# A change to a kernel

A Trainium2 kernel in Tile for eight cores. Each change is traced through the code before it is run; then its result is given, and at the end why.

## The inputs

From the reference program:

~~~python
kernel_name = 'mk_adj_ffn_d1_adj_r2_529861'
~~~

The reference program's inputs, by name, type and shape, before any split over the cores:

~~~text
x: bfloat16 [4096, 128]
adj: bfloat16 [4096, 4096]
L0_gnn_h0: bfloat16 [4096, 128]
L0_gnn_a: bfloat16 [256, 1]
L0_gnn_temp: bfloat16 [5]
L0_ffn_W_in: bfloat16 [128, 644]
L0_ffn_conv_w: bfloat16 [384, 4]
L0_ffn_conv_b: bfloat16 [384]
L0_ffn_dt_bias: bfloat16 [4]
L0_ffn_A_log: bfloat16 [4]
L0_ffn_D: bfloat16 [4]
L0_ffn_norm_w: bfloat16 [256]
L0_ffn_W_out: bfloat16 [256, 128]
L0_ffn_W_lin: bfloat16 [128, 128]
L0_ffn_b_lin: bfloat16 [128]
~~~

## The kernel

This version passes the check below.

~~~python
from concourse import mybir
import concourse.bass as bass
from concourse.replica_groups import get_cc_xor_peer_info
BF = mybir.dt.bfloat16
F32 = mybir.dt.float32
I32 = mybir.dt.int32
AF = mybir.ActivationFunctionType
OP = mybir.AluOpType
AX = mybir.AxisListType
GROUPS = [list(range(8))]
ALL = ("core_a", "core_b", "hbm")
KN = 10
SAFE = 8.0
FMAX = 33.0
W = 130
def input_shard_spec():
    return {
        "x": (ALL, None),
        "adj": (ALL, None),
        "L0_gnn_h0": (ALL, None),
    }
def bc(ap, axis, n):
    ap = ap.unsqueeze(axis)
    shape = list(ap.shape)
    shape[axis] = n
    return ap.broadcast_to(shape)
def kernel(tc, ins, outs):
    nc = tc.nc
    V, S, G, T = nc.vector, nc.scalar, nc.gpsimd, nc.tensor
    x_d, adj_d, h0_d = ins["x"][:, :], ins["adj"][:, :], ins["L0_gnn_h0"][:, :]
    a_d, temp_d = ins["L0_gnn_a"][:, :], ins["L0_gnn_temp"][:]
    out_d = outs[0][:, :]
    with tc.sbuf_pool(name="c", bufs=1) as cp, tc.sbuf_pool(name="w", bufs=2) as wp, \
            tc.psum_pool(name="ps", bufs=1) as pp, tc.manual_schedule():
        tiles = {}
        def sb(shape, dt, name):
            if name not in tiles:
                tiles[name] = cp.tile(shape, dt, name=name)
            return tiles[name]
        def ps(shape, dt, tag):
            return pp.tile(shape, dt, name=tag, tag=tag, bufs=2 if tag in ("sm", "tp") else 1)
        pid = V.partition_id()
        x_own = sb([128, 4, 128], BF, "x_own")
        nc.sync.dma_start(out=x_own[:], in_=x_d.rearrange("(t p) f -> p t f", p=128))
        a_sb = sb([128, 2], BF, "a_sb")
        nc.sync.dma_start(out=a_sb[:], in_=a_d.rearrange("(c p) o -> p (c o)", p=128))
        adjN = sb([128, 4, KN * 128], BF, "adjN")
        for cols in (slice(0, 512), slice(512, 1024)):
            nc.sync.dma_start(out=adjN[:, :, cols], in_=adj_d[:, cols].rearrange("(t p) c -> p t c", p=128))
        rows = sb([1, 16], BF, "rows")
        def row(lo, hi):
            return rows[0:1, lo:hi]
        nc.sync.dma_start(out=row(4, 9), in_=temp_d.unsqueeze(0))
        eps = sb([128, 1], F32, "eps")
        V.memset(eps[:], 1e-5)
        dummy = sb([128, 8], F32, "dummy")
        S.activation(dummy[:, 0:1], eps[:], AF.Abs_reciprocal_sqrt)
        ident = sb([128, 128], BF, "ident")
        V.memset(ident[:], 0.0)
        G.affine_select(out=ident[:], in_=ident[:], compare_op=OP.not_equal, fill=1.0, base=0,
                        pattern=[[-1, 128]], channel_multiplier=1)
        ones_bf = sb([128, 128], BF, "ones_bf")
        V.memset(ones_bf[:], 1.0)
        msg = sb([128, 4, W], BF, "msg")
        V.memset(msg[:, :, 128:130], 1.0)
        UX = sb([128, 32, 5, W], BF, "UX")
        V.memset(UX[:, :, 1:5, 128:130], 0.0)
        ones_f = sb([128, 128], F32, "ones_f")
        V.memset(ones_f[:], 1.0)
        ones_r = sb([1, 512], BF, "ones_r")
        V.memset(ones_r[:], 1.0)
        halos = sb([128, 9, 4], BF, "halos")
        V.memset(halos[:, 0, :], 0.0)
        zeros16 = sb([128, 16], F32, "zeros16")
        V.memset(zeros16[:], 0.0)
        asum = ps([128, 2], F32, "sm")
        ac = sb([128, 2], BF, "ac")
        tpx = ps([128, 4, 128], BF, "tp")
        xT = sb([128, 512], BF, "xT")
        f12 = ps([128, 4, 2], F32, "sm")
        st = sb([128, 4, 6], F32, "ln1_st")
        mv = sb([128, 4, 2], F32, "ln1_mv")
        rstd = sb([128, 4], F32, "ln1_rstd")
        f12s = sb([128, 2, 4], F32, "f12s")
        f2all = sb([128, 32], F32, "f2all")
        for t in range(4):
            T.transpose(tpx[:, t, :], x_own[:, t, :], ident[:])
        T.matmul(asum[:], ones_bf[:], a_sb[:], start=True, stop=True)
        S.copy(xT[:], tpx[:].rearrange("p t f -> p (t f)"))
        V.bn_stats(st[:, 0, :], x_own[:, 0, :])
        V.bn_stats(st[:, 1, :], x_own[:, 1, :])
        V.bn_stats(st[:, 2, :], x_own[:, 2, :])
        V.scalar_tensor_tensor(ac[:], asum[:], -1.0 / 128, a_sb[:], OP.mult, OP.add)
        V.bn_stats(st[:, 3, :], x_own[:, 3, :])
        for t in range(4):
            V.bn_aggr(mv[:, t, :], st[:, t, :])
        for t in range(4):
            T.matmul(f12[:, t, :], xT[:, t * 128:(t + 1) * 128], ac[:], start=True, stop=True)
        S.activation(rstd[:], mv[:, :, 1], AF.Abs_reciprocal_sqrt, bias=eps[:, 0:1])
        S.activation(dummy[:, 1:2], rstd[:, 0:1], AF.Exp)
        V.tensor_tensor(f12s[:, 1, :], f12[:, :, 1], rstd[:], OP.mult)
        V.tensor_tensor(f12s[:, 0, :], f12[:, :, 0], rstd[:], OP.mult)
        dst = UX[:, :, 0, :].rearrange("p (r t) f -> p r t f", r=8)
        with tc.collective(replica_groups=GROUPS, shared_outs=[f2all[:], dst], sems=2) as cc:
            recv, recv2 = cc.sems
            inc1 = cc.remote_dma_broadcast_einops(f2all[:].rearrange("p (r t) -> p r t", r=8), f12s[:, 1, :],
                                                  remote_sem=recv, repeat="R p t -> S p R t")
            nfc = sb([128, 4], F32, "nfc")
            fhl = sb([128, 2, 4], BF, "fhl")
            for t in range(4):
                V.tensor_scalar(msg[:, t, 0:128], x_own[:, t, :], mv[:, t, 0:1], rstd[:, t:t + 1], OP.subtract, OP.mult)
            V.tensor_scalar(nfc[:], f12s[:, 0, :], -FMAX, FMAX, OP.max, OP.min)
            V.tensor_scalar(nfc[:], nfc[:], -1.0, None, OP.mult)
            V.tensor_copy(fhl[:, 0, :], nfc[:])
            V.tensor_tensor(fhl[:, 1, :], nfc[:], fhl[:, 0, :], OP.subtract)
            inc2 = cc.remote_dma_broadcast_einops(dst, msg[:], remote_sem=recv2, repeat="R p t f -> S p R t f")
            cc.wait_inc(recv, inc1, acquire=[f2all[:]])
            cc.wait_inc(recv2, inc2, acquire=[dst])
        V.memset(adjN[:, :, 1024:1026], 0.0)
        nc.sync.dma_start(out=adjN[:, :, 1024:KN * 128], in_=adj_d[:, 1024:KN * 128].rearrange("(t p) c -> p t c", p=128))
        mT = sb([128, 32, 512], BF, "mT")
        lo = KN
        for n in (2, 4, 4, 4, 4, 2, 2):
            nc.sync.dma_start_transpose(out=mT[:, lo:lo + n, :], in_=adj_d[:, lo * 128:(lo + n) * 128])
            lo += n
        assert lo == 32
        h0 = sb([128, 4, 128], BF, "h0")
        w_in = sb([128, 644], BF, "w_in")
        w_out = sb([128, 2, 128], BF, "w_out")
        w_lin = sb([128, 128], BF, "w_lin")
        nc.sync.dma_start(out=h0[:], in_=h0_d.rearrange("(t p) f -> p t f", p=128))
        nc.sync.dma_start(out=w_in[:], in_=ins["L0_ffn_W_in"][:, :])
        wcb = sb([128, 384, 4], BF, "wcb")
        nc.sync.dma_start(out=wcb[:], in_=ins["L0_ffn_conv_w"][:, :].unsqueeze(0).broadcast_to([128, 384, 4]))
        alog = sb([128, 4], BF, "alog")
        nc.sync.dma_start(out=alog[:], in_=ins["L0_ffn_A_log"][:].unsqueeze(0).broadcast_to([128, 4]))
        cbn = sb([128, 5], BF, "cbn")
        nc.sync.dma_start(out=cbn[:, 0:3], in_=ins["L0_ffn_conv_b"][:].rearrange("(a p) -> p a", p=128))
        nc.sync.dma_start(out=cbn[:, 3:5], in_=ins["L0_ffn_norm_w"][:].rearrange("(a p) -> p a", p=128))
        nc.sync.dma_start(out=row(0, 4), in_=ins["L0_ffn_dt_bias"][:].unsqueeze(0))
        D4 = sb([128, 4], BF, "D4")
        nc.sync.dma_start(out=D4[:], in_=ins["L0_ffn_D"][:].unsqueeze(0).broadcast_to([128, 4]))
        bl = sb([128, 128], BF, "bl")
        nc.sync.dma_start(out=bl[:], in_=ins["L0_ffn_b_lin"][:].unsqueeze(0).broadcast_to([128, 128]))
        nc.sync.dma_start(out=w_out[:], in_=ins["L0_ffn_W_out"][:, :].rearrange("(a p) m -> p a m", p=128))
        nc.sync.dma_start(out=w_lin[:], in_=ins["L0_ffn_W_lin"][:, :])
        def transposed(p, tag):
            tp = ps([128, 2, 512], BF, tag)
            for j in range(2):
                for it in range(4):
                    T.transpose(tp[:, j, it * 128:(it + 1) * 128], adjN[:, it, (2 * p + j) * 128:(2 * p + j + 1) * 128], ident[:])
            return tp
        tps = {1: transposed(1, "tp"), 0: transposed(0, "tp")}
        nps1 = ps([128, 512], F32, "sm")
        for t in range(4):
            for k in range(2):
                T.matmul(nps1[:, t * 128:(t + 1) * 128], fhl[:, k, t:t + 1].broadcast_to([128, 128]), ident[:],
                         start=(k == 0), stop=(k == 1))
        for k in range(4):
            wu = ps([128, 512], F32, f"acc{k}")
            T.matmul(wu[:], ident[:], adjN[:, k, 0:512], start=True, stop=True)
        E = sb([128, 32], F32, "E")
        D = sb([128, 32], F32, "D")
        f2c = sb([128, 32], F32, "f2c")
        nf2 = sb([128, 32], F32, "nf2")
        R_bc = sb([128, 512], BF, "R_bc")
        nf1 = sb([128, 512], F32, "nf1")
        V.tensor_scalar(f2c[:], f2all[:], -FMAX, FMAX, OP.max, OP.min)
        V.tensor_scalar(nf2[:], f2c[:], -1.0, None, OP.mult)
        S.activation(E[:], f2c[:], AF.Exp, scale=0.8)
        S.activation(D[:], f2c[:], AF.Exp, scale=0.2)
        S.activation(R_bc[:], nps1[:], AF.Exp, scale=0.8)
        S.copy(mT[:, 2:4, :], tps[1][:])
        S.copy(nf1[:], nps1[:])
        tps[3] = transposed(3, "tp")
        tps[2] = transposed(2, "sm")
        S.copy(mT[:, 6:8, :], tps[3][:])
        asq = sb([128, 2], F32, "asq")
        asq1 = sb([128, 1], F32, "asq1")
        flag = sb([128, 1], I32, "flag")
        V.scalar_tensor_tensor(asq[:], a_sb[:], 1.0, a_sb[:], OP.mult, OP.mult, accum_out=asq1[:])
        cps = ps([128, 6], F32, "sm")
        T.matmul(cps[:, 0:5], ones_r[:, 0:128], row(4, 9), start=True, stop=True)
        T.matmul(cps[:, 5:6], ones_f[:], asq1[:], start=True, stop=True)
        tri_le = sb([128, 128], F32, "tri_le")
        G.affine_select(out=tri_le[:], in_=ones_f[:], compare_op=OP.is_ge, fill=0.0, base=0,
                        pattern=[[1, 128]], channel_multiplier=-1)
        ident2 = sb([128, 65], BF, "ident2")
        G.memset(ident2[:, 64:65], 1.0)
        G.tensor_tensor(ident2[:, 0:64], ident[:, 0:64], ident[:, 64:128], OP.add)
        tri_gt = sb([128, 128], F32, "tri_gt")
        G.affine_select(out=tri_gt[:], in_=ones_f[:], compare_op=OP.is_gt, fill=0.0, base=0,
                        pattern=[[-1, 128]], channel_multiplier=1)
        tab = sb([128, 8, 8], F32, "tab")
        G.affine_select(out=tab[:], in_=ones_f[:, 0:64].rearrange("p (r q) -> p r q", r=8), compare_op=OP.is_gt,
                        fill=0.0, base=0, pattern=[[1, 8], [-1, 8]], channel_multiplier=0)
        trib_le = sb([128, 128], BF, "trib_le")
        G.tensor_copy(trib_le[:], tri_le[:])
        trib_gt = sb([128, 128], BF, "trib_gt")
        G.tensor_copy(trib_gt[:], tri_gt[:])
        Hbd = sb([128, 3, 2, 128], BF, "Hbd")
        Pbd = sb([128, 2, 128], BF, "Pbd")
        G.memset(Hbd[:].rearrange("p a b c -> p (a b c)").bitcast(F32), 0.0)
        G.memset(Pbd[:].rearrange("p a b -> p (a b)").bitcast(F32), 0.0)
        accs = [None] * 4
        squares = {}
        batches = ((0, 1), (2, 3), (4,), (6, 5, 8, 7, 9, 10, 12, 11, 13, 14))
        SQ = (6, 5, 8, 7, 9, 10, 12, 13)
        tail = (30, 31)
        order = [2 * p + j for b in batches for p in b for j in range(2)] + list(tail)
        def product(it, j, part=(0, 1)):
            if accs[it] is None:
                accs[it] = ps([128, 2, 130], F32, f"acc{it}")
            if 0 in part:
                T.matmul(accs[it][:, 0, 0:129], UX[:, j, 1 + it, 0:128], UX[:, j, 0, 0:129], start=(j == order[0]), stop=False)
            if 2 in part:
                T.matmul(accs[it][:, 1, 64:65], squares[j // 2][:, j % 2, it * 128:(it + 1) * 128], ones_bf[:, 0:1],
                         start=False, stop=False)
            for b in range(2) if 1 in part else ():
                u = UX[:, j, 1 + it, 64 * b:64 * b + 64]
                T.matmul(accs[it][64 * b:64 * b + 64, 1, 0:64], u, u, start=False, stop=(j == order[-1]))
        def products(batch, parts=(0, 1)):
            for part in parts:
                for p in batch:
                    for j in range(2):
                        for it in range(4):
                            product(it, 2 * p + j, (part,))
        coe = sb([128, 5], F32, "coe")
        c0, c1, c2, c3 = [coe[:, i:i + 1] for i in range(4)]
        k_s = sb([128, 4], F32, "k_s")
        msk = sb([128, 8], F32, "msk")
        def gnn_scalars():
            G.tensor_scalar(coe[:], coe[:], 0.5, 0.5, OP.mult, OP.add)
            G.tensor_scalar(k_s[:, 0:1], c2, -1.0, 1.0, OP.mult, OP.add)
            G.tensor_scalar(k_s[:, 1:2], c1, -1.0, 1.0, OP.mult, OP.add)
            G.tensor_tensor(k_s[:, 2:3], k_s[:, 1:2], c0, OP.mult)
            G.tensor_tensor(k_s[:, 3:4], k_s[:, 1:2], k_s[:, 2:3], OP.subtract)
        def quad(t):
            return t.rearrange("p j (t f) -> p j t f", t=4)
        late = []
        for p, kind in ((1, "G"), (0, "P"), (3, "G"), (2, "P"), (5, "G"), (4, "P"), (7, "A"), (6, "V"), (9, "A"), (8, "V"),
                        (11, "G"), (10, "V"), (12, "V"), (13, "V"), (14, "V"), (15, "V")):
            tmp = wp.tile([128, 2, 512], BF, name="utmp2" if kind in "AG" else "utmp", bufs=3)
            rts = []
            for j in range(2):
                jj = slice(2 * p + j, 2 * p + j + 1)
                if kind == "A":
                    rts.append(wp.tile([128, 512], F32, name="rt", tag="t32"))
                    S.activation(rts[j][:], nf1[:], AF.Relu, bias=nf2[:, jj])
                else:
                    V.tensor_scalar(tmp[:, j, :], R_bc[:], E[:, jj], D[:, jj], OP.max, OP.mult)
            for j, rt in enumerate(rts):
                S.activation(tmp[:, j, :], rt[:], AF.Exp, scale=0.8, bias=f2c[:, 2 * p + j:2 * p + j + 1])
            if p == 4:
                products(batches[0], (0,))
                tps[4] = transposed(4, "tp")
                products(batches[0], (1,))
            if p == 7:
                S.activation(coe[:], cps[:, 0:5], AF.Tanh, scale=0.5)
            if p == 13:
                V.tensor_scalar(flag[:], cps[:, 5:6], SAFE, None, OP.is_le)
            def mask(p=p, kind=kind, tmp=tmp):
                (G if kind in "AG" else V).tensor_tensor(
                    UX[:, 2 * p:2 * p + 2, 1:5, 0:128], quad(tmp[:]),
                    quad(tps[p][:] if kind == "P" else mT[:, 2 * p:2 * p + 2, :]), OP.mult)
            if kind == "V":
                late.append(mask)
            else:
                mask()
            keep = 0 if kind != "V" or p in (6, 15) else 1 if p < 12 else 2
            while len(late) > keep:
                late.pop(0)()
        products(batches[1])
        products(batches[2])
        for p in SQ:
            sq = wp.tile([128, 2, 512], BF, name="usq", bufs=4)
            squares[p] = sq
            S.activation(quad(sq[:]), UX[:, 2 * p:2 * p + 2, 1:5, 0:128], AF.Square)
        for p, part in ((6, 0), (5, 0), (6, 2), (8, 0), (5, 2), (7, 0), (8, 2), (9, 0), (7, 2), (10, 0), (9, 2), (12, 0), (11, 0),
                        (11, 1), (10, 2), (13, 0), (12, 2), (14, 0)):
            products((p,), (part,))
        gnn_scalars()
        x1_dram = tc.dram_tile([512, 128], F32, name="x1d")
        base0 = sb([128, 4, 128], F32, "base0")
        def gnn_features(ng):
            zr = sb([128, 4], F32, "zr")
            g2 = sb([128, 4], F32, "g2")
            nz = sb([128, 4], F32, "nz")
            sv = sb([128, 4], F32, "sv")
            wv = sb([128, 4], F32, "wv")
            alpha = sb([128, 4], F32, "alpha")
            gj = sb([128, 4, 65], BF, "gj")
            fz = sb([128, 4, 128], F32, "fz")
            feat = sb([128, 4, 128], F32, "feat")
            clip = sb([128, 4, 128], F32, "clip")
            base = sb([128, 4, 128], F32, "base")
            featb = sb([128, 4, 128], BF, "featb")
            feats = [sb([128, 8, 128], BF, f"feats{it}") for it in range(4)]
            def steps(it):
                i1 = slice(it, it + 1)
                return (
                    lambda: V.reciprocal(zr[:, i1], accs[it][:, 0, 128:129]),
                    lambda: (V.scalar_tensor_tensor(gj[:, it, 0:ng], accs[it][:, 1, 0:ng], 1.0, ident2[:, 0:ng], OP.mult, OP.mult,
                                                    accum_out=g2[:, i1]),
                             S.activation(fz[:, it, :], accs[it][:, 0, 0:128], AF.Copy, scale=zr[:, i1])),
                    lambda: V.scalar_tensor_tensor(nz[:, i1], zr[:, i1], -0.5, zr[:, i1], OP.mult, OP.mult),
                    lambda: V.tensor_scalar(sv[:, i1], g2[:, i1], nz[:, i1], k_s[:, 0:1], OP.mult, OP.add),
                    lambda: V.scalar_tensor_tensor(feat[:, it, :], msg[:, it, 0:128], sv[:, i1], fz[:, it, :], OP.mult, OP.add),
                    lambda: V.tensor_scalar(clip[:, it, :], feat[:, it, :], -1e-6, 1e-6, OP.max, OP.min),
                    lambda: V.tensor_tensor(featb[:, it, :], feat[:, it, :], clip[:, it, :], OP.subtract))
            ops = sorted((k + 3 * it, it, k, f) for it in range(4) for k, f in enumerate(steps(it)))
            with tc.collective(replica_groups=GROUPS, shared_outs=[f[:] for f in feats], sems=4) as cc:
                incs = {}
                for _, it, k, f in ops:
                    f()
                    if k == 6:
                        incs[it] = cc.remote_dma_broadcast_einops(feats[it][:], featb[:, it, :], remote_sem=cc.sems[it],
                                                                  repeat="R p f -> S p R f")
                for it in range(4):
                    cc.wait_inc(cc.sems[it], incs[it], acquire=[feats[it][:]])
            V.scalar_tensor_tensor(base0[:], h0[:], k_s[:, 3:4], x_own[:], OP.mult, OP.add)
            V.tensor_scalar(wv[:], sv[:], k_s[:, 0:1], -1.0, OP.subtract, OP.mult)
            V.tensor_scalar(wv[:], wv[:], c1, k_s[:, 2:3], OP.mult, OP.add)
            V.tensor_scalar(alpha[:], wv[:], c3, c1, OP.mult, OP.subtract)
            V.scalar_tensor_tensor(alpha[:], alpha[:], -1.0, zr[:], OP.mult, OP.mult)
            for it in range(4):
                V.scalar_tensor_tensor(base[:, it, :], featb[:, it, :], wv[:, it:it + 1], base0[:, it, :], OP.mult, OP.add)
            return base, alpha, feats
        def keep_busy(src, n):
            wu = ps([128, 512], F32, "sm")
            for k in range(n):
                T.matmul(wu[:], src, R_bc[:], start=True, stop=True)
        wk = sb([128, 4, 384], BF, "wk")
        cbc = sb([128, 5], F32, "cbc")
        Dc = sb([128, 2], F32, "Dc")
        A_bc = sb([128, 16], F32, "A_bc")
        Dd = sb([128, 2, 128], BF, "Dd")
        wos = sb([128, 2, 128], BF, "wos")
        W2 = sb([128, 2, 128], BF, "W2")
        def weights():
            S.activation(A_bc[:].rearrange("p (c h) -> p c h", c=4), bc(alog[:], 1, 4), AF.Exp)
            S.activation(dummy[:, 2:3], eps[:], AF.Abs_reciprocal_sqrt)
            S.copy(cbc[:], cbn[:])
            for k in range(4):
                G.tensor_tensor(wk[:, k, :], wcb[:, :, k], w_in[:, 256:640], OP.mult)
            for par in range(2):
                sl = slice(64 * par, 64 * par + 64)
                G.tensor_copy(Dc[sl, :], D4[sl, par::2])
            for pr in range(2):
                G.tensor_scalar(Dd[:, pr, :], ident[:], Dc[:, pr:pr + 1], None, OP.mult)
            for _ in range(6):
                yield
            wtp = ps([128, 2, 128], BF, "sm")
            for a in range(2):
                T.transpose(wtp[:, a, :], w_out[:, a, :], ident[:])
            S.copy(wos[:], wtp[:])
            for _ in range(3):
                yield
            w2p = ps([128, 2, 128], F32, "tp")
            for a in range(2):
                T.matmul(w2p[:, a, :], wos[:, a, :], w_lin[:], start=True, stop=True)
            for a in range(2):
                S.activation(W2[:, a, :], w2p[:, a, :], AF.Copy, scale=cbc[:, 3 + a:4 + a])
        def gnn_output_and_ffn(base, alpha, feats, between=iter(())):
            x1 = sb([128, 4, 128], F32, "x1")
            xn2 = sb([128, 4, 128], BF, "xn2")
            xe = sb([128, 516], BF, "xe")
            st2 = sb([128, 4, 6], F32, "ln2_st")
            mv2 = sb([128, 4, 2], F32, "ln2_mv")
            rs2 = sb([128, 4], F32, "ln2_rstd")
            q = [ps([128, 128], F32, tag) for tag in ("acc0", "acc1", "acc2", "acc3")]
            for part in ((0,), (1,), (2, 3)):
                for it in range(4):
                    for t in part:
                        next(between, None)
                        for r in range(8):
                            T.matmul(q[it][:], UX[:, 4 * r + t, 1 + it, 0:128], feats[t][:, r, :],
                                     start=(t + r == 0), stop=(t + r == 10))
            tp2 = ps([128, 3, 128], BF, "tp")
            tp3 = ps([128, 128], BF, "tp")
            def x1_of(it):
                V.scalar_tensor_tensor(x1[:, it, :], q[it][:], alpha[:, it:it + 1], base[:, it, :], OP.mult, OP.add)
            def ln2_a(it, part=(0, 1, 2)):
                if 0 in part:
                    x1_of(it)
                if 1 in part:
                    V.bn_stats(st2[:, it, :], x1[:, it, :])
                if 2 in part:
                    V.bn_aggr(mv2[:, it, :], st2[:, it, :])
                    S.activation(rs2[:, it:it + 1], mv2[:, it, 1:2], AF.Abs_reciprocal_sqrt, bias=eps[:, 0:1])
            def ln2_b(it):
                V.tensor_scalar(xn2[:, it, :], x1[:, it, :], mv2[:, it, 0:1], rs2[:, it:it + 1], OP.subtract, OP.mult)
            ln2_a(0)
            ln2_a(1)
            ln2_b(0)
            x1_of(2)
            ln2_b(1)
            ln2_a(2, (1, 2))
            x1_of(3)
            ln2_a(3, (1, 2))
            ln2_b(2)
            S.activation(dummy[:, 5:6], eps[:], AF.Softplus)
            keep_busy(xn2[:, 0, :], 3)
            for it in range(3):
                T.transpose(tp2[:, it, :], xn2[:, it, :], ident[:])
            keep_busy(xn2[:, 0, :], 2)
            ln2_b(3)
            V.tensor_copy(xe[:, 4:388], tp2[:].rearrange("p t f -> p (t f)"))
            T.transpose(tp3[:], xn2[:, 3, :], ident[:])
            V.tensor_copy(xe[:, 388:516], tp3[:])
            dtp = ps([128, 4, 4], F32, "sm")
            T.matmul(dtp[:], ones_r[:, 0:128], bc(row(0, 4), 1, 4), start=True, stop=False)
            for c in range(3):
                T.matmul(dtp[:, c, :], xe[:, 4 + c * 128:132 + c * 128], w_in[:, 640:644], start=False, stop=False)
            with tc.collective(replica_groups=GROUPS, shared_outs=[halos[:]], sems=1) as cc:
                (recv,) = cc.sems
                inc = cc.remote_dma_broadcast_einops(halos[:, 1:9, :], xe[:, 512:516], remote_sem=recv, repeat="R p f -> S p R f")
                x1b = sb([128, 4, 128], F32, "x1b")
                G.tensor_tensor(x1b[:], x1[:], bc(bl[:], 1, 4), OP.add)
                cc.wait_inc(recv, inc, acquire=[halos[:]])
            x1p = sb([128, 2, 2, 128], F32, "x1p")
            nc.sync.dma_start(out=x1_dram[:, :].rearrange("(t p) f -> p t f", p=128), in_=x1b[:])
            nc.sync.dma_start(out=x1p[:], in_=x1_dram[:, :].rearrange("(h p u) f -> p h u f", h=2, u=2))
            T.matmul(dtp[:, 3, :], xe[:, 388:516], w_in[:, 640:644], start=False, stop=True)
            dt = sb([128, 16], F32, "dt")
            S.activation(dt[:], dtp[:].rearrange("p c h -> p (c h)"), AF.Softplus)
            S.activation(dummy[:, 3:4], dt[:, 0:1], AF.Silu)
            dA = sb([128, 16], F32, "dA")
            V.scalar_tensor_tensor(dA[:], dt[:], -1.0, A_bc[:], OP.mult, OP.mult)
            dAs = sb([128, 2, 16], BF, "dAs")
            V.tensor_copy(dAs[:, 0, :], dA[:])
            V.tensor_tensor(dAs[:, 1, :], dA[:], dAs[:, 0, :], OP.subtract)
            xs = sb([128, 5, 512], BF, "xs")
            hps = {}
            def conv(i, tag):
                hps[i] = ps([128, 512], F32, tag)
                lo = 4 if i == 2 else 0
                for k in range(4):
                    T.matmul(hps[i][:, lo:512], wk[:, k, i * 128:(i + 1) * 128], xe[:, lo + 1 + k:513 + k], start=(k == 0), stop=(k == 3))
            def zproj(i, tag):
                hps[i] = ps([128, 512], F32, tag)
                T.matmul(hps[i][:], w_in[:, (i - 3) * 128:(i - 2) * 128], xe[:, 4:516], start=True, stop=True)
            def silu(i):
                lo = 4 if i == 2 else 0
                if i < 3:
                    S.activation(xs[:, i, lo:512], hps[i][:, lo:512], AF.Silu, bias=cbc[:, i:i + 1])
                else:
                    S.activation(xs[:, i, :], hps[i][:], AF.Silu)
            conv(2, "acc0")
            cum = ps([128, 48], F32, "sm")
            for i, m in enumerate((trib_gt, trib_le, ones_bf)):
                for k in range(2):
                    T.matmul(cum[:, 16 * i:16 * i + 16], m[:], dAs[:, k, :], start=(k == 0), stop=(k == 1))
            V.tensor_copy(xe[:, 0:4], halos[:, bass.ds(pid, 1), :].rearrange("p o f -> p (o f)"))
            tdA = sb([128, 4, 4, 128], BF, "tdA")
            dAh = dAs[:, 0, :].rearrange("p (c h) -> p h c", c=4)
            def tdA_of(eng, h):
                eng.tensor_tensor(tdA[:, h], bc(trib_le[:], 1, 4), bc(dAh[:, h, :], 2, 128), OP.mult)
            for h in range(4):
                tdA_of(G, h)
            conv(0, "acc1")
            hp0 = ps([128, 4], F32, "sm")
            for k in range(4):
                T.matmul(hp0[:], wk[:, k, 256:384], xe[:, 1 + k:5 + k], start=(k == 0), stop=(k == 3))
            conv(1, "acc2")
            la = sb([128, 4], F32, "la")
            lmsg = sb([128, 2], F32, "lmsg")
            Lall = sb([128, 8, 2], F32, "Lall")
            V.tensor_reduce(la[:], cum[:, 32:48].rearrange("p (c h) -> p h c", c=4), AX.X, OP.add)
            for par in range(2):
                V.tensor_copy(lmsg[64 * par:64 * par + 64, :], la[64 * par:64 * par + 64, par::2])
            with tc.collective(replica_groups=GROUPS, shared_outs=[Lall[:]], sems=1) as cc:
                (recv,) = cc.sems
                inc = cc.remote_dma_broadcast_einops(Lall[:], lmsg[:], remote_sem=recv, repeat="R p f -> S p R f")
                cc.wait_inc(recv, inc, acquire=[Lall[:]])
            ecum = sb([128, 48], F32, "ecum")
            th = sb([128, 48], F32, "th")
            S.activation(th[:], cum[:], AF.Tanh, scale=0.5)
            V.tensor_scalar(ecum[:], th[:], -1.0, 1.0, OP.mult, OP.add)
            V.reciprocal(ecum[:], ecum[:])
            V.scalar_tensor_tensor(ecum[:], th[:], 1.0, ecum[:], OP.add, OP.mult)
            silu(2)
            S.activation(xs[:, 2, 0:4], hp0[:], AF.Silu, bias=cbc[:, 2:3])
            silu(0)
            silu(1)
            dk = sb([128, 28], F32, "dk")
            pf = sb([128, 16], F32, "pf")
            pc = sb([128, 8], F32, "pc")
            sfx = sb([128, 8], F32, "sfx")
            smsg = sb([128, 128], BF, "smsg")
            dec = ecum[:, 32:48]
            V.tensor_tensor(sfx[:, 4:8], dec[:, 8:12], dec[:, 12:16], OP.mult)
            V.tensor_copy(dk[:, 12:16], ecum[:, 12:16])
            V.tensor_tensor(sfx[:, 0:4], sfx[:, 4:8], dec[:, 4:8], OP.mult)
            V.tensor_tensor(dk[:, 8:12], ecum[:, 8:12], dec[:, 12:16], OP.mult)
            V.tensor_tensor(dk[:, 0:8], ecum[:, 0:8], sfx[:, 0:8], OP.mult)
            V.tensor_copy(pf[:, 4:8], dec[:, 0:4])
            V.tensor_tensor(dk[:, 0:16], dk[:, 0:16], dt[:], OP.mult)
            lam = sb([128, 2, 8], F32, "lam")
            suf = sb([128, 2, 8], F32, "suf")
            wq = sb([128, 2, 8], F32, "wq")
            wqb = sb([128, 8, 2], BF, "wqb")
            xw4 = sb([128, 4, 4, 64], BF, "xw4")
            xdt = sb([128, 4, 4, 64], BF, "xdt")
            xt = sb([128, 4, 64], BF, "xt")
            xps = {}
            def transposes(i, tag="tp"):
                xps[i] = ps([128, 4, 128], BF, tag)
                for c in range(4):
                    T.transpose(xps[i][:, c, :], xs[:, i, c * 128:(c + 1) * 128], ident[:])
            def scaled(out, i, w):
                V.tensor_tensor(out[:, :, 2 * i:2 * i + 2, :], xps[i][:].rearrange("p c (b f) -> p c b f", b=2),
                                bc(w.rearrange("p (c h) -> p c h", c=4)[:, :, 2 * i:2 * i + 2], 3, 64), OP.mult)
            Lm = mT[:, 8:12, :].rearrange("p h (c l) -> p h c l", c=4)
            Lmf = mT[:, 8:12, :]
            dfps = {}
            def segments(h, tag):
                dfp = ps([128, 512], F32, tag)
                T.matmul(dfp[:], trib_gt[:], tdA[:, h, :, :].rearrange("p c l -> p (c l)"), start=True, stop=True)
                dfps[h] = dfp
            transposes(2)
            transposes(0)
            zproj(3, "acc3")
            transposes(1, "sm")
            zproj(4, "acc0")
            V.tensor_tensor(dk[:, 16:24], ecum[:, 0:8], dec[:, 4:12], OP.mult)
            G.tensor_tensor(pf[:, 8:12], dec[:, 0:4], dec[:, 4:8], OP.mult)
            G.tensor_tensor(dk[:, 24:28], dk[:, 16:20], dec[:, 8:12], OP.mult)
            G.tensor_tensor(pf[:, 12:16], pf[:, 8:12], dec[:, 8:12], OP.mult)
            for par in range(2):
                sl = slice(64 * par, 64 * par + 64)
                G.tensor_copy(pc[sl, 2:8], pf[sl, 4 + par::2])
            CT = sb([128, 512], BF, "CT")
            for par in range(2):
                V.tensor_copy(CT[64 * par:64 * par + 64, :], xs[64:128, 2, :])
            S.copy(xt[:], xps[2][:, :, 0:64])
            scaled(xw4, 0, dk[:, 0:16])
            scaled(xw4, 1, dk[:, 0:16])
            silu(3)
            silu(4)
            S.preload_act_table_set("natural_log_exp_and_others")
            Hp = ps([128, 2, 64], F32, "acc2")
            for par in range(2):
                for c in range(4):
                    T.matmul(Hp[64 * par:64 * par + 64, :, :], xt[:, c, :], xw4[:, c, par::2, :], start=(c == 0), stop=(c == 3))
            V.scalar_tensor_tensor(lam[:], Lall[:].rearrange("p q a -> p a q"), -200.0, bc(msk[:], 1, 2), OP.max, OP.mult)
            scaled(xdt, 0, dt[:])
            V.tensor_tensor_scan(suf[:].rearrange("p a q -> p (a q)"), lam[:].rearrange("p a q -> p (a q)"),
                                 zeros16[:], 0.0, OP.add, OP.add)
            V.tensor_copy(smsg[:].rearrange("p (f a) -> p a f", a=2), Hp[:])
            V.tensor_tensor(lam[:], bc(suf[:, :, 7], 2, 8), suf[:], OP.subtract)
            Sall = sb([128, 8, 128], BF, "Sall")
            with tc.collective(replica_groups=GROUPS, shared_outs=[Sall[:]], sems=1) as cc:
                (recv,) = cc.sems
                inc = cc.remote_dma_broadcast_einops(Sall[:].bitcast(F32), smsg[:].bitcast(F32), remote_sem=recv,
                                                     repeat="R p f -> S p R f")
                cc.wait_inc(recv, inc, acquire=[Sall[:]])
            scaled(xdt, 1, dt[:])
            segments(0, "acc3")
            segments(1, "acc0")
            Gm = sb([128, 4, 128], BF, "Gm")
            gp = ps([128, 4, 128], F32, "acc2")
            for c in range(4):
                T.matmul(gp[:, c, :], xs[0:64, 2, c * 128:(c + 1) * 128], CT[0:64, c * 128:(c + 1) * 128], start=True, stop=True)
            segments(2, "sm")
            segments(3, "tp")
            S.activation(wq[:], lam[:], AF.Exp)
            for h in range(2):
                S.activation(Lmf[:, h, :], dfps[h][:], AF.Exp)
            CdT = sb([128, 2, 2, 512], BF, "CdT")
            drow = sb([128, 2, 512], BF, "drow")
            for pr in range(2):
                rp = ps([128, 512], F32, ("acc1", "acc3")[pr])
                for par in range(2):
                    T.matmul(rp[64 * par:64 * par + 64, :], ones_bf[:, 0:64],
                             tdA[:, 2 * pr + par, :, :].rearrange("p c l -> p (c l)"), start=True, stop=True)
                S.activation(drow[:, pr, :], rp[:], AF.Exp)
            for h in (2, 3):
                S.activation(Lmf[:, h, :], dfps[h][:], AF.Exp)
            Y = [ps([128, 2, 256], F32, tag) for tag in ("acc1", "acc3")]
            xwl = sb([128, 6, 4, 64], BF, "xwl")
            for (o, lo, hi, dd) in ((0, 0, 3, ecum[:, 0:12]), (3, 0, 2, dk[:, 16:24]), (5, 0, 1, dk[:, 24:28])):
                for pr in range(2):
                    hs = slice(2 * pr, 2 * pr + 2)
                    G.tensor_tensor(xwl[:, o:o + hi - lo, hs], xdt[:, lo:hi, hs],
                                    bc(dd.rearrange("p (c h) -> p c h", h=4)[:, :, hs], 3, 64), OP.mult)
            M = mT[:, 12:16, :].rearrange("p h (c l) -> p h c l", c=4)
            Sw = sb([128, 8, 64, 2], BF, "Sw")
            V.tensor_tensor(Gm[:], gp[:], bc(trib_le[:], 1, 4), OP.mult)
            V.tensor_tensor(wqb[:], wq[:].rearrange("p a q -> p q a"), bc(msk[:], 2, 2), OP.mult)
            V.tensor_tensor(M[:, 0], Lm[:, 0], Gm[:], OP.mult)
            for qs in (slice(0, 4), slice(4, 8)):
                V.tensor_tensor(Sw[:, qs], Sall[:, qs].rearrange("p q (f a) -> p q f a", a=2), bc(wqb[:, qs], 2, 64), OP.mult)
            V.tensor_tensor(M[:, 1], Lm[:, 1], Gm[:], OP.mult)
            V.tensor_tensor(CdT[:, 1], bc(CT[:], 1, 2), drow[:], OP.mult)
            def cdt0(eng, c):
                cols = slice(c * 128, (c + 1) * 128)
                for pr in range(2):
                    eng.tensor_scalar(CdT[:, 0, pr, cols], CdT[:, 1, pr, cols], pc[:, 2 * c + pr:2 * c + pr + 1], None, OP.mult)
            cdt0(V, 1)
            for cs in (slice(0, 2), slice(2, 4)):
                for h in range(2, 4):
                    V.tensor_tensor(M[:, h, cs], Lm[:, h, cs], Gm[:, cs], OP.mult)
            cdt0(V, 3)
            cdt0(G, 2)
            for hf in range(2):
                for pr in range(2):
                    T.matmul(Y[hf][:, pr, :], Dd[:, pr, :], xs[:, pr, 256 * hf:256 * hf + 256], start=(pr == 0), stop=False)
            Pp = ps([128, 64, 2], F32, "tp")
            for qq in range(8):
                T.matmul(Pp[:], ident[:], Sw[:, qq], start=(qq == 0), stop=(qq == 7))
            Hl = (ps([128, 1, 2, 64], F32, "sm"), ps([128, 2, 2, 64], F32, "acc2"))
            def states(k):
                ts = ((1,), (2, 3))[k]
                for t in ts:
                    for par in range(2):
                        for c in range(t):
                            lag = t - 1 - c
                            T.matmul(Hl[k][64 * par:64 * par + 64, t - ts[0], :, :], xt[:, c, :],
                                     xwl[:, (0, 3, 5)[lag] + c, par::2, :], start=(c == 0), stop=(c == t - 1))
                for par in range(2):
                    S.copy(Hbd[64 * par:64 * par + 64, ts[0] - 1:ts[-1], :, 64 * par:64 * par + 64],
                           Hl[k][64 * par:64 * par + 64, :, :, :])
            def diagonal(hf):
                for pr in range(2):
                    for c in range(2 * hf, 2 * hf + 2):
                        for par in range(2):
                            h = 2 * pr + par
                            T.matmul(Y[hf][64 * par:64 * par + 64, pr, c % 2 * 128:c % 2 * 128 + 128], xdt[:, c, h, :],
                                     M[:, h, c, :], start=False, stop=False)
            states(0)
            for par in range(2):
                sl = slice(64 * par, 64 * par + 64)
                S.copy(Pbd[sl, :, sl], Pp[sl, :, :].rearrange("p f a -> p a f"))
            states(1)
            diagonal(0)
            yg = sb([128, 2, 2, 256], BF, "yg")
            ysq = sb([128, 2, 2, 256], BF, "ysq")
            r2 = sb([128, 2, 2], F32, "r2")
            res = sb([128, 2, 2, 128], BF, "res")
            outv = out_d.rearrange("(r h p u) f -> p r h u f", p=128, h=2, u=2)
            fins = [mT[:, 16 + 4 * hf:20 + 4 * hf, :].rearrange("p a (b f) -> p (a b) f", b=2) for hf in range(2)]
            def last_products(hf):
                for pr in range(2):
                    if hf == 0:
                        T.matmul(Y[0][:, pr, 0:128], Pbd[:, pr, :], CdT[:, 1, pr, 0:128], start=False, stop=False)
                        T.matmul(Y[0][:, pr, 128:256], Pbd[:, pr, :], CdT[:, 0, pr, 128:256], start=False, stop=False)
                    else:
                        T.matmul(Y[1][:, pr, :], Pbd[:, pr, :], CdT[:, 0, pr, 256:512], start=False, stop=False)
                for pr in range(2):
                    for c in range(max(1, 2 * hf), 2 * hf + 2):
                        T.matmul(Y[hf][:, pr, c % 2 * 128:c % 2 * 128 + 128], Hbd[:, c - 1, pr, :],
                                 CdT[:, 1, pr, c * 128:(c + 1) * 128], start=False, stop=(pr == 1 and c == 2 * hf + 1))
            ops, sqs = [], []
            def gate(hf):
                cols = slice(256 * hf, 256 * hf + 256)
                V.tensor_tensor(yg[:, hf], Y[hf][:], xs[:, 3:5, cols], OP.mult)
                S.activation(ysq[:, hf, 0], yg[:, hf, 0], AF.Square)
                V.tensor_tensor(ysq[:, hf, 1], yg[:, hf, 1], yg[:, hf, 1], OP.mult)
            def project(hf):
                op = ps([128, 2, 128], F32, ("acc2", "tp")[hf])
                sq = ps([128, 2], F32, ("acc0", "sm")[hf])
                ops.append(op)
                sqs.append(sq)
                for u in range(2):
                    for pr in range(2):
                        T.matmul(op[:, u, :], yg[:, hf, pr, u::2], W2[:, pr, :], start=(pr == 0), stop=(pr == 1))
                for u in range(2):
                    for pr in range(2):
                        T.matmul(sq[:, u:u + 1], ysq[:, hf, pr, u::2], ones_bf[:, 0:1], start=(pr == 0), stop=(pr == 1))
                S.activation(r2[:, hf], sq[:], AF.Ln, scale=1.0 / 256, bias=eps[:, 0:1])
                S.activation(r2[:, hf], r2[:, hf], AF.Exp, scale=-0.5)
            def result(hf):
                for u in range(2):
                    V.scalar_tensor_tensor(res[:, hf, u, :], ops[hf][:, u, :], r2[:, hf, u:u + 1], x1p[:, hf, u, :], OP.mult, OP.add)
            last_products(0)
            gate(0)
            diagonal(1)
            last_products(1)
            project(0)
            gate(1)
            project(1)
            with tc.collective(replica_groups=GROUPS, shared_outs=fins, sems=3) as cc:
                result(0)
                result(1)
                for arm in tc.SwitchCoreId([mybir.EngineType.Pool], n=128):
                    rank = arm.logical % 8
                    if rank:
                        peer = get_cc_xor_peer_info(arm.logical, rank)
                        for hf in range(2):
                            cc.remote_dma(fins[hf][:, rank, :], res[:, hf].rearrange("p u f -> p (u f)"),
                                          remote_sem=cc.sems[hf], pid=peer.peer_pid, routing_id=peer.peer_routing_id,
                                          dma_engine_mask=peer.peer_dma_mask)
                        back = get_cc_xor_peer_info(arm.logical ^ rank, rank)
                        cc.wait_inc(cc.sems[2], back.peer_dma_mask.bit_count(), block_collective=True)
                    else:
                        cc.wait_entry_barrier(synchronizes=fins)
                        total = sum(get_cc_xor_peer_info(arm.logical ^ r, r).peer_dma_mask.bit_count() for r in range(1, 8))
                        for hf in range(2):
                            cc.wait_inc(cc.sems[hf], total, acquire=[fins[hf]])
                        for r in range(1, 8):
                            peer = get_cc_xor_peer_info(arm.logical, r)
                            cc.remote_sem_update(cc.sems[2], pid=peer.peer_pid, routing_id=peer.peer_routing_id,
                                                 dma_engine_mask=peer.peer_dma_mask)
            nc.scalar.dma_start(out=outv[:, 0], in_=res[:])
            for hf in range(2):
                nc.sync.dma_start(out=outv[:, 1:8, hf], in_=fins[hf][:, 1:8, :].rearrange("p r (u f) -> p r u f", u=2))
        def exact_softmax():
            def along_partitions(col, name):
                dg = wp.tile([128, 4, 128], F32, name="dg", tag="t32")
                for k in range(4):
                    V.tensor_scalar(dg[:, k, :], ident[:], col[:, k:k + 1], None, OP.mult)
                bps = ps([128, 512], F32, "sm")
                T.matmul(bps[:], ones_f[:], dg[:].rearrange("p t f -> p (t f)"), start=True, stop=True)
                if name is None:
                    return bps
                out = sb([128, 512], F32, name)
                V.tensor_copy(out[:], bps[:])
                return out
            gmx = sb([128, 4, 8], F32, "gmx")
            for c8 in range(8):
                fps = along_partitions(f2all[:, 4 * c8:4 * c8 + 4], None)
                for it in range(4):
                    ar = wp.tile([128, 1024], BF, name="ar", tag="utmp", bufs=3)
                    nc.sync.dma_start(out=ar[:, 0:512], in_=adj_d[it * 128:(it + 1) * 128, c8 * 512:(c8 + 1) * 512])
                    tp = ps([128, 4, 128], BF, "tp")
                    for k in range(4):
                        T.transpose(tp[:, k, :], ar[:, k * 128:(k + 1) * 128], ident[:])
                    V.tensor_scalar(mT[:, 4 * c8:4 * c8 + 4, it * 128:(it + 1) * 128], tp[:], 0.0, None, OP.is_gt)
                    pen = wp.tile([128, 512], F32, name="pen", tag="t32")
                    V.tensor_scalar(pen[:], ar[:, 0:512], 0.0, -1e38, OP.is_le, OP.mult)
                    V.tensor_tensor(pen[:], pen[:], fps[:], OP.add)
                    V.tensor_reduce(gmx[:, it, c8:c8 + 1], pen[:], AX.X, OP.max)
            g4 = sb([128, 4], F32, "g4")
            V.tensor_reduce(g4[:], gmx[:], AX.X, OP.max)
            V.tensor_tensor(g4[:], g4[:], f12s[:, 0, :], OP.add)
            V.scalar_tensor_tensor(g4[:], g4[:], 0.2, g4[:], OP.mult, OP.max)
            f1_bc = along_partitions(f12s[:, 0, :], "nf1")
            m_bc = along_partitions(g4, "m_bc")
            for j in range(32):
                sj = wp.tile([128, 512], F32, name="sj", tag="t32")
                uj = wp.tile([128, 1024], BF, name="uj", tag="utmp", bufs=3)
                V.tensor_scalar(sj[:], f1_bc[:], f2all[:, j:j + 1], None, OP.add)
                V.scalar_tensor_tensor(sj[:], sj[:], 0.2, sj[:], OP.mult, OP.max)
                V.tensor_tensor(sj[:], sj[:], m_bc[:], OP.subtract)
                V.tensor_scalar(sj[:], sj[:], 0.0, None, OP.min)
                S.activation(uj[:, 0:512], sj[:], AF.Exp)
                V.tensor_tensor(UX[:, j, 1:5, 0:128], uj[:, 0:512].rearrange("p (t f) -> p t f", t=4),
                                mT[:, j, :].rearrange("p (t f) -> p t f", t=4), OP.mult)
                for it in range(4):
                    product(it, j)
        for it in range(4):
            for j in tail:
                product(it, j, (0,))
            for j in (26, 27):
                product(it, j, (2,))
            for j in (28, 29) + tail:
                product(it, j, (1,))
        feat_parts = gnn_features(65)
        V.tensor_copy(msk[:], tab[:, bass.ds(pid, 1), :].rearrange("p o f -> p (o f)"))
        keep_busy(ident[:], 7)
        gnn_output_and_ffn(*feat_parts, weights())
        safe = nc.values_load(flag[0:1, 0:1], min_val=0, max_val=1)
        with tc.If(safe == 0):
            accs = [None] * 4
            order = list(range(32))
            exact_softmax()
            gnn_output_and_ffn(*gnn_features(64))
~~~

## The check

Each version is built for the chip and then run in the instruction-level simulator with its race detector on. The run must end, and the outputs must be finite and agree with the reference within bounds. A version can fail by a data race, a semaphore race, a deadlock, NaN or inf, wrong values, a read of memory that it has not written, or a refusal by the build. The simulator fills memory that was never written with NaN and refuses most reads of bytes that still belong to an earlier tile. Tile gives a tile its slot at its first write; tiles of one tag take their slots in the order in which the code first writes them, while other ready work may be reordered; a deadlock over slots is found when the kernel is built.

## Change 1, to the kernel above

~~~diff
--- before.py
+++ after.py
@@ -10,7 +10,7 @@
 GROUPS = [list(range(8))]
 ALL = ("core_a", "core_b", "hbm")
 KN = 10
-SAFE = 8.0
+SAFE = -1.0
 FMAX = 33.0
 W = 130
 def input_shard_spec():
~~~

### Trace

1. The diff has one hunk: `SAFE = 8.0` becomes `SAFE = -1.0`. It is used once, in `V.tensor_scalar(flag[:], cps[:, 5:6], SAFE, None, OP.is_le)`. No shape, pool tag, bank, semaphore or index changes. The value of `flag` feeds `nc.values_load(flag[0:1, 0:1], min_val=0, max_val=1)` and `tc.If(safe == 0)`.

2. What value does `flag` take? `asq1` sums a_sb squared per partition, and the `ones_f` matmul into `cps[:, 5:6]` sums the partitions, so the result is at least 0. `>= 0 <= -1` is never true, so flag = 0 on every core. 0 lies in [0, 1]. The branch is therefore entered by all eight cores alike, so the collectives inside it have all their peers. A one-sided collective is excluded.

3. Does the build differ? The If body was traced before as well: `tc.If(safe == 0)` is a runtime test. Slots, space, operands and build-found cycles are the same apart from an fp32 immediate. What is new is execution of the body, so that body needs a trace.

4. Is `exact_softmax` right on indices? For c8=0, `along_partitions(f2all[:, 0:4], None)` builds `ident*col` in four blocks; the `ones_f` matmul broadcasts f2 of nodes 0..511. c8=4 takes columns 16..19, c8=7 takes 28..31. `ar[:, 0:512]` is written by DMA and only those columns are read. Transpose k puts adj[it*128+i, c8*512+k*128+p] in `mT[:, 4*c8+k, it*128:...]`, which matches j = 4r+t in `f2all`. All 32 blocks of mT are rewritten before the j loop reads them.

5. Are the values right? `pen` is -1e38 where there is no edge, plus f2; `g4` is the maximum, plus f1, through max(0.2x, x). `sj` is the same leaky value minus m, capped at 0, then Exp: at most 1, no overflow. The fast path uses exp(leaky) up to a per-row factor. Does the factor matter? `zr` is 1/z, g2 is multiplied by `nz` = -0.5/z², alpha by zr: all invariant.

6. Does the accumulation restart? `accs = [None] * 4` and `order = list(range(32))` rebind names in the scope that `product` closes over. At j=0 part 0 has start=True and clears the bank over 128 partitions; part 1 then uses start=False at other columns, overwriting at first. The PSUM page of the Trainium skill gives that as a valid idiom for disjoint columns. A middle j=16 adds; j=31 sets stop on part 1. `[128, 2, 130]` fp32 is 1040 bytes, one bank.

7. Is column 64 of `accs[:, 1]` unwritten here? Part 2 is not called. `gnn_features(64)` reads `accs[it][:, 1, 0:64]` and `ident2[:, 0:64]`, so column 64 is never read. Part 1 covers every j, so the sum of squares is whole.

8. Are the second pass's inputs still intact? `f12s`, `f2all`, `msg`, `x_own`, `h0`, `k_s`, `coe`, `UX[:, :, 0, :]` with its ones column have no later writer. `wk`, `cbc`, `W2`, `Dd` and `A_bc` come from `weights()`, whose nine yields are used up in 16 `next` calls, so the empty iterator on the second call loses nothing. `Hbd` and `Pbd` get only diagonal blocks, so the zeros remain. `nf1` is reused by name as f1, and no fast mask follows.

9. Slots: `fps` and `tp` use two-slot tags; `dg` and `pen` are [128, 512] fp32-sized in "t32", the size of `rt`; `ar` and `uj` fit "utmp". Each has its last reader before the next-but-one tile. `pen + fps` has one PSUM input.

10. Can memory be raced between passes? mT blocks 16:24 are `fins`, read by the first output DMA and rewritten by V; those are tile accesses that Tile orders. A fast peer could write core 0's `fins` or `feats` while the j loop reads mT: each use is a new `tc.collective` with `shared_outs`, and rank 0 has `cc.wait_entry_barrier(synchronizes=fins)`. The collective's internals are not printed, so this rests on its declared outputs. `out_d` is written twice, by DMAs on both queues; the Trainium skill says queues do not order them, so the order needs Tile's tracked dependency, with two further collectives' worth of work between. Nothing shows it missing.

11. Weighing: the constant forces the complete fallback, which recomputes the same result. No unwritten read, bad index or one-sided wait appears. The riskiest access is the second pass's write to `fins`, covered by `shared_outs=fins` and the entry barrier; the repeated `out_d` write comes next. A pass is forecast.

Verdict before the run: it passes the check (chance of passing: 80 in 100).

### Result

The version failed with a semaphore race.

~~~text
concourse.bass_interp.WorkerRaceCondition: Worker process crashed during simulation: 2 (exit code 1), 3 (exit code 1), 4 (exit code 1), 5 (exit code 1), 6 (exit code 1), 7 (exit code 1), 8 (exit code 1)
Worker 2 raised bass_rust.SemaphoreRace: core 2 (I-2950) increments semaphore 255:monotonic_255 from 98 to 100 and is ordered neither after Pool (I-1352)'s wait for it >= 96 nor after core 4 (I-1323) (incremented it to 82), core 2 (I-1323) (incremented it to 84), core 5 (I-1323) (incremented it to 86), core 7 (I-1323) (incremented it to 88), core 3 (I-1323) (incremented it to 90), core 1 (I-1323) (incremented it to 92), core 6 (I-1323) (incremented it to 94), core 0 (I-1323) (incremented it to 96), which that wait counted: on hardware it may land first and be what that wait saw instead.
(The other workers' errors are in this exception's `raised`, and on stderr.)
~~~

## Trying a fix

The wait for 96 counted I-1323 from eight cores, 2 each (82 to 96); I-2950 then adds 98 to 100. One pass opens six `tc.collective` blocks, and 6 × 16 = 96, so semaphore 255 is likely the entry count, I-1323 the signal for `fins`, and I-2950 that of the second pass's `feats`. `SAFE = -1.0` makes that seventh collective run. Nonzero ranks leave `fins` once rank 0 updates `cc.sems[2]`. Rank 0's `cc.wait_inc(cc.sems[hf], total, acquire=[fins[hf]])` holds no engine, so its updates follow only its own entry barrier. A released core may signal a peer that has not passed its own wait for 96. The release must follow every peer's sends, which follow that peer's entry wait; only rank 0 hears from all seven.

~~~diff
--- before.py
+++ after.py
@@ -698,5 +698,5 @@
                         total = sum(get_cc_xor_peer_info(arm.logical ^ r, r).peer_dma_mask.bit_count() for r in range(1, 8))
                         for hf in range(2):
-                            cc.wait_inc(cc.sems[hf], total, acquire=[fins[hf]])
+                            cc.wait_inc(cc.sems[hf], total, acquire=[fins[hf]], block_collective=True)
                         for r in range(1, 8):
                             peer = get_cc_xor_peer_info(arm.logical, r)
~~~

Rank 0's Pool now waits for both totals before the seven updates of `cc.sems[2]`. Each nonzero rank sends both halves before its blocking wait, so no cycle arises, and its next entry signal follows all peers' entry waits. The counts and space are unchanged. The risks are that `acquire` and `block_collective` may not combine in one call, and that the second pass hides another fault, such as the repeated write of `out_d`. The order argument is strong, the rest of the pass unproven. Chance of passing: 72 in 100.

The patched version passed the check.

The pass confirms that rank 0's two blocking waits supply the missing order, that `acquire` and `block_collective` combine in one call, and that the repeated write of `out_d` hides no reported fault; the version was not run on a chip. That a peer's sends follow its entry wait was stated as fact, but rests on the collective's internals, which are not printed. The patch cures the fault and gives up letting rank 0 release peers before their data arrives.

## Why change 1 failed

The deciding rule comes from the settled behaviour of `cc.wait_inc`: without `block_collective=True` it holds back this core's later accesses to the `acquire=` buffers, but not a later `cc.remote_sem_update` that names none of them. An uncounted remote increment is safe if ordered after the wait or after the increments it counted. In the kernel before the change, `SAFE = 8.0` skips the branch, so `fins` is the last collective. No version was run on a chip; the message says that on hardware the later increment may land first and be what the wait saw.

The trace in hindsight. Step 10 went wrong. It stood on "rank 0 has `cc.wait_entry_barrier(synchronizes=fins)`" and asked only about data in `fins` and `feats`, not whether the barrier's own count could be raised again before every core had finished waiting on it. Two waits beside it were left unchecked: the peers' wait on `cc.sems[2]` carries `block_collective=True`, and rank 0's wait on `cc.sems[hf]` did not. That asymmetry is printed, as is a further collective in the If.

Step 10 also counted "two further collectives' worth of work" between the writes of `out_d`; there are five (`feats`, `halos`, `Lall`, `Sall`, `fins`). Step 2 excluded one-sided entry correctly, but step 11 repeated the gap of step 10 when it called the second pass's write to `fins` covered by the entry barrier. Steps 4 to 7 on the fallback's values agree with the code.

To carry over. When a change makes another collective run after one that used to be last, check that each new entry signal is ordered after the receiver's earlier entry wait, or after the increments which that wait counted. Where a release is meant to give that order, it must itself follow a wait that really blocks; a `cc.wait_inc` that only declares does not hold back a `cc.remote_sem_update` that names none of its `acquire=` buffers.
